# Start-up order of the row sums, a two-half scratch tile, new store groups, and the last row's tail moved to the vector engine

A Trainium2 kernel in raw Bass, reviewed for correctness before it was run.

## The reference

~~~python
import numpy as np
import jax
import jax.numpy as jnp
def _softmax(x, axis=-1):
    return jax.nn.softmax(x, axis=axis)
def _gelu(x):
    return jax.nn.gelu(x, approximate=True)
def _silu(x):
    return jax.nn.silu(x)
def _sigmoid(x):
    return jax.nn.sigmoid(x)
def _layernorm(x, axis=-1, eps=1e-05):
    m = jnp.mean(x, axis=axis, keepdims=True)
    v = jnp.var(x, axis=axis, keepdims=True)
    return (x - m) / jnp.sqrt(v + eps)
def _scatter_add(tgt, idx, src, axis=0):
    return tgt.at[idx].add(src)
def _segment_sum(src, seg, n):
    return jax.ops.segment_sum(src, seg, n)
kernel_name = 'mk_adj_resnorm_d1_adj_r2_9b4b28'
def setup_inputs(seed: int=0):
    np.random.seed(seed)
    _w = jnp.asarray
    def _rec_inputs():
        import jax
        import jax.numpy as jnp
        _gk = jax.random.key(seed)
        x = -0.0005207 + 1.001 * jax.random.normal(jax.random.fold_in(_gk, 1), (4096, 128), jnp.float32)
        _a = jax.random.bernoulli(jax.random.fold_in(_gk, 2), 0.000976562, (4096, 4096))
        _a = jnp.logical_or(_a, jnp.eye(4096, dtype=bool))
        _af = _a.astype(jnp.float32)
        _af = _af * jax.random.uniform(jax.random.fold_in(_gk, 3), (4096, 4096), jnp.float32, 0.05, 1)
        adj = _af
        return (x, adj)
    x, adj = _rec_inputs()
    def _L0_gnn_setup():
        import jax, jax.numpy as jnp
        import numpy as np
        N, IN_DIM, HID = (4096, 128, 128)
        def _gcn_layer(x, adj, W, b):
            d_inv_sqrt = (jnp.sum(adj, axis=1) + 1e-09) ** (-0.5)
            msg = d_inv_sqrt[:, None] * adj * d_inv_sqrt[None, :] @ x
            return jax.nn.relu(msg @ W + b)
        key = jax.random.key(seed)
        ks = jax.random.split(key, 9)
        feature_x = jax.random.normal(ks[0], (N, IN_DIM), dtype=jnp.float32)
        spatial_x = jax.random.normal(ks[1], (N, IN_DIM), dtype=jnp.float32)
        adj = jax.random.uniform(ks[2], (N, N), dtype=jnp.float32)
        s_in = 1.0 / np.sqrt(IN_DIM)
        s_hid = 1.0 / np.sqrt(2 * HID)
        W_f = jax.random.uniform(ks[3], (IN_DIM, HID), dtype=jnp.float32, minval=-s_in, maxval=s_in)
        b_f = jax.random.uniform(ks[4], (HID,), dtype=jnp.float32, minval=-s_in, maxval=s_in)
        W_s = jax.random.uniform(ks[5], (IN_DIM, HID), dtype=jnp.float32, minval=-s_in, maxval=s_in)
        b_s = jax.random.uniform(ks[6], (HID,), dtype=jnp.float32, minval=-s_in, maxval=s_in)
        W_att = jax.random.uniform(ks[7], (2 * HID, 1), dtype=jnp.float32, minval=-s_hid, maxval=s_hid)
        b_att = jax.random.uniform(ks[8], (1,), dtype=jnp.float32, minval=-s_hid, maxval=s_hid)
        return {'feature_x': feature_x, 'spatial_x': spatial_x, 'adj': adj, 'W_f': W_f, 'b_f': b_f, 'W_s': W_s, 'b_s': b_s, 'W_att': W_att, 'b_att': b_att}
    _L0_gnn_all = _L0_gnn_setup()
    _L0_gnn_in = {k: v for k, v in _L0_gnn_all.items() if k in ('spatial_x', 'W_f', 'b_f', 'W_s', 'b_s', 'W_att', 'b_att')}
    del _L0_gnn_all
    return {'x': x, 'adj': adj, 'L0_gnn_spatial_x': _L0_gnn_in['spatial_x'], 'L0_gnn_W_f': _L0_gnn_in['W_f'], 'L0_gnn_b_f': _L0_gnn_in['b_f'], 'L0_gnn_W_s': _L0_gnn_in['W_s'], 'L0_gnn_b_s': _L0_gnn_in['b_s'], 'L0_gnn_W_att': _L0_gnn_in['W_att'], 'L0_gnn_b_att': _L0_gnn_in['b_att']}
def reference(x, adj, L0_gnn_spatial_x, L0_gnn_W_f, L0_gnn_b_f, L0_gnn_W_s, L0_gnn_b_s, L0_gnn_W_att, L0_gnn_b_att):
    import jax
    import jax.numpy as jnp
    def _L0_gnn_ref(feature_x, spatial_x, adj, W_f, b_f, W_s, b_s, W_att, b_att):
        import jax, jax.numpy as jnp
        import numpy as np
        N, IN_DIM, HID = (4096, 128, 128)
        def _gcn_layer(x, adj, W, b):
            d_inv_sqrt = (jnp.sum(adj, axis=1) + 1e-09) ** (-0.5)
            msg = d_inv_sqrt[:, None] * adj * d_inv_sqrt[None, :] @ x
            return jax.nn.relu(msg @ W + b)
        H_f = _gcn_layer(feature_x, adj, W_f, b_f)
        H_s = _gcn_layer(spatial_x, adj, W_s, b_s)
        H_cat = jnp.concatenate([H_f, H_s], axis=1)
        attn = jax.nn.sigmoid(H_cat @ W_att + b_att)
        return attn * H_f + (1.0 - attn) * H_s
    x = _layernorm(x + _L0_gnn_ref(x, L0_gnn_spatial_x, adj, L0_gnn_W_f, L0_gnn_b_f, L0_gnn_W_s, L0_gnn_b_s, L0_gnn_W_att, L0_gnn_b_att), axis=-1)
    return x
_drawn_inputs = setup_inputs
def setup_inputs(seed=0):
    import zlib
    import numpy as np
    out = dict(_drawn_inputs(seed))
    spreads = {}
    factors = {'L0_gnn_b_f': 3.271, 'L0_gnn_b_s': 2.998, 'L0_gnn_W_att': 5.685}
    for name, (base, spread) in spreads.items():
        noise = np.random.default_rng([zlib.crc32(name.encode()), seed]).standard_normal(out[name].shape)
        drawn = base * np.exp(spread * noise) if base else spread * noise
        out[name] = jnp.asarray(drawn.astype(out[name].dtype))
    for name, factor in factors.items():
        out[name] = (out[name] * factor).astype(out[name].dtype)
    return out
~~~

## The kernel before

This version passed the check below.

~~~python
from contextlib import ExitStack
import concourse.bass as bass
from concourse import mybir
ALU = mybir.AluOpType
ACT = mybir.ActivationFunctionType
AX = mybir.AxisListType
F32 = mybir.dt.float32
F32R = mybir.dt.float32r
BF16 = mybir.dt.bfloat16
P = 128
Q = 4
B = P // Q
UNIT = 8
SLOTS = 3
SPLITS = 3
XB = 4
LEAD = 4
ROWS = 4
OUT_ROWS = 4
def build(nc, x, adj, sx, W_f, b_f, W_s, b_s, W_att, b_att, out):
    N, F = x.shape
    H = W_f.shape[1]
    H2 = 2 * H
    T = N // P
    CB = N // Q
    assert F == P and H == P and T == CB // B
    late = []
    for a in range(T // 2):
        late += [a] if a == T - 2 - a else [a, T - 2 - a]
    late = late[:T - 1]
    loads = [(1, r) for r in range(T)] + [(2, r) for r in late]
    units, first_unit, last_unit = [], [], []
    for n, (p, r) in enumerate(loads):
        first_unit.append(len(units))
        lo, hi = (0, r + 1) if p == 1 else (r + 1, T)
        for left in range((hi - lo + UNIT - 1) // UNIT, 0, -1):
            m = (hi - lo + left - 1) // left
            units.append((n, r, lo, m))
            lo += m
        last_unit.append(len(units) - 1)
    row_units = [range(first_unit[n], last_unit[n] + 1) for n in range(len(loads))]
    def pair_at(r):
        w = r + LEAD // 2
        return [w] if w < T // 2 else []
    def sums_after(k):
        n, r = units[k][:2]
        if loads[n][0] == 2:
            return []
        spread = {1: [4], 2: [2, 2], 3: [1, 1, 1], 4: [1, 1, 1, 1]}[len(row_units[n])]
        i = k - first_unit[n]
        sums = [(r, Q - 1)] if i == 0 and r > 0 and len(row_units[n - 1]) == 3 else []
        if r + 1 < T:
            sums += [(r + 1, c) for c in range(sum(spread[:i]), sum(spread[:i + 1]))]
        return sums
    def degrees_before(k):
        rows = []
        for r in range(1, T):
            one = first_unit[r] == last_unit[r]
            if k == (last_unit[r - 1] if one else last_unit[r] - 1 if len(row_units[r]) < 4 else last_unit[r] - 2):
                rows.append(r)
        return ([0] if k == 0 else []) + rows
    K2 = first_unit[T]
    def buffer(k):
        return k % 2 if k < K2 else (2, K2 % 2, 1 - K2 % 2)[(k - K2) % 3]
    def before_in_buffer(k):
        return max((j for j in range(max(0, k - 3), k) if buffer(j) == buffer(k)), default=None)
    def pieces(k):
        m = units[k][3]
        return [(0, UNIT // 2), (UNIT // 2, m)] if m > UNIT // 2 and k < K2 else [(0, m)]
    def piece_count(k, h):
        return 2 * k + (1 if h == 0 and len(pieces(k)) == 2 else 2)
    def due(k, lag):
        return [n for n in range(len(loads)) if last_unit[n] + lag == k]
    def finished(k, lag):
        return [n - (T - 1) for n in due(k, lag) if n >= T - 1]
    L_STORE = 1
    L_SUM, L_RELU, L_GATE, L_STATS, L_NORM = 2, 4, 6, 8, 9
    H_F, H_S, H_ALL = slice(0, H), slice(H, H2), slice(0, H2)
    Y_OUT, XS = slice(H2, H2 + F), slice(H2 + F, H2 + 2 * F)
    adj_v = adj.rearrange("(c r x) (q y) -> r q x c y", c=Q, x=B, q=Q)
    x_v = x.rearrange("(c r x) f -> c x r f", c=Q, x=B)
    sx_v = sx.rearrange("(c r x) f -> c x r f", c=Q, x=B)
    out_v = out.rearrange("(c r x) f -> c x r f", c=Q, x=B)
    bf_v = b_f.rearrange("(a h) -> a h", a=1).to_broadcast([P, H])
    bs_v = b_s.rearrange("(a h) -> a h", a=1).to_broadcast([P, H])
    watt_v = W_att.rearrange("h a -> a h").to_broadcast([P, H2])
    batt_v = b_att.rearrange("(a h) -> a h", a=1).to_broadcast([P, 1])
    with ExitStack() as ctx:
        def sb(name, shape, dt=F32):
            return ctx.enter_context(nc.sbuf_tensor(name, shape, dt))
        def ps(name, shape, dt=F32):
            return ctx.enter_context(nc.psum_tensor(name, shape, dt))
        def sem(name):
            return ctx.enter_context(nc.semaphore(name))
        Y = sb("Y", [P, T, 2 * H2], F32R)
        part = sb("part", [P, T, H2])
        xres = sb("xres", [P, T, F])
        sxs = sb("sxs", [P, 2, XB, F])
        raw = sb("raw", [P, SLOTS, Q, CB])
        Ah = sb("Ah", [P, SPLITS, UNIT * P], F32R)
        Al = sb("Al", [P, SPLITS, UNIT * P], F32R)
        xT = sb("xT", [P, 4 * P])
        junk = sb("junk", [P, CB], BF16)
        rs = sb("rs", [P, T, Q])
        degw = sb("degw", [P, P])
        degs = sb("degs", [P, T])
        D = sb("D", [P, T])
        ident = sb("ident", [P, P])
        same_x = sb("same_x", [P, P])
        ones = sb("ones", [P, 1])
        mhalf = sb("mhalf", [P, 1])
        epsc = sb("epsc", [P, 1])
        Wfs = sb("Wfs", [P, H2])
        bias = sb("bias", [P, H2])
        watt = sb("watt", [P, H2])
        batt = sb("batt", [P, 1])
        fin = sb("fin", [P, ROWS, 2 * H2])
        lg = sb("lg", [P, ROWS, 2])
        st6 = sb("st6", [P, 6])
        mv = sb("mv", [P, ROWS, 4])
        turned = ps("turned", [P, 3, UNIT * P])
        acc = ps("acc", [P, 2, 2 * H2])
        ps_x = turned[:, 2, 0:4 * P]
        ps_y = turned[:, 2, 4 * P:8 * P]
        raw_in = [sem(f"raw_in{i}") for i in range(SLOTS)]
        feat_in = [sem(f"feat_in{i}") for i in range(2)]
        weights_in = sem("weights_in")
        const_in = sem("const_in")
        pool_const = sem("pool_const")
        pool_step = sem("pool_step")
        turned_ok = sem("turned_ok")
        high_ok = sem("high_ok")
        low_ok = sem("low_ok")
        used = sem("used")
        rs_act = sem("rs_act")
        degw_ok = sem("degw_ok")
        deg_ok = sem("deg_ok")
        degs_ok = sem("degs_ok")
        D_ok = sem("D_ok")
        Yh_ok = sem("Yh_ok")
        Yl_ok = sem("Yl_ok")
        xT_ps = sem("xT_ps")
        xT_ok = sem("xT_ok")
        xw_ps = sem("xw_ps")
        xw_ok = sem("xw_ok")
        part_ok = sem("part_ok")
        base_ok = sem("base_ok")
        whole_ok = sem("whole_ok")
        sums_ok = sem("sums_ok")
        h_ok = sem("h_ok")
        relu_ok = sem("relu_ok")
        hw_ok = sem("hw_ok")
        logit_ok = sem("logit_ok")
        gate_ok = sem("gate_ok")
        dif_ok = sem("dif_ok")
        xs_ok = sem("xs_ok")
        gated_ok = sem("gated_ok")
        y_ok = sem("y_ok")
        stats_ok = sem("stats_ok")
        aggr_ok = sem("aggr_ok")
        vare_ok = sem("vare_ok")
        rstd_ok = sem("rstd_ok")
        norm_ok = sem("norm_ok")
        stored = sem("stored")
        block = ctx.enter_context(nc.Block())
        def raw_free(eng, n):
            if n < SLOTS:
                return
            p, r = loads[n - SLOTS]
            eng.wait_ge(turned_ok, 2 * (last_unit[n - SLOTS] + 1))
            if p == 1:
                eng.wait_ge(rs_act, Q * (r + 1))
        SYNC_QUADRANTS, ACT_QUADRANTS = (0, 1), (2, 3)
        def load_raw(eng, n, quadrants):
            p, r = loads[n]
            y0 = 0 if p == 1 else B * (r + 1)
            for q in quadrants:
                eng.dma_start(raw[B * q:B * (q + 1), n % SLOTS, :, y0:CB],
                              adj_v[r, q, :, :, y0:CB]).then_inc(raw_in[n % SLOTS], 16)
        def raw_here(eng, n):
            eng.wait_ge(raw_in[n % SLOTS], 16 * Q * (n // SLOTS + 1))
        def load_features(eng, m):
            if m >= 2:
                eng.wait_ge(xT_ps, XB // 2 * (m - 1))
            for c in range(Q):
                eng.dma_start(xres[B * c:B * (c + 1), XB * m:XB * (m + 1), :],
                              x_v[c, :, XB * m:XB * (m + 1), :]).then_inc(feat_in[m % 2], 16)
                eng.dma_start(sxs[B * c:B * (c + 1), m % 2, :, :],
                              sx_v[c, :, XB * m:XB * (m + 1), :]).then_inc(feat_in[m % 2], 16)
        stores, done = [], set()
        for j in range(T):
            r = loads[T - 1 + j][1]
            done.add(r)
            a = OUT_ROWS * (r // OUT_ROWS)
            if done >= set(range(a, a + OUT_ROWS)):
                stores.append((j + 1, a))
        @block.sync
        def _(sp):
            load_features(sp, 0)
            sp.dma_start(Wfs[:, 0:H], W_f).then_inc(weights_in, 16)
            sp.dma_start(Wfs[:, H:H2], W_s).then_inc(weights_in, 16)
            load_raw(sp, 0, SYNC_QUADRANTS)
            sp.dma_start(bias[:, 0:H], bf_v).then_inc(const_in, 16)
            sp.dma_start(bias[:, H:H2], bs_v).then_inc(const_in, 16)
            sp.dma_start(watt[:, :], watt_v).then_inc(const_in, 16)
            sp.dma_start(batt[:, :], batt_v).then_inc(const_in, 16)
            load_features(sp, 1)
            for n in range(1, len(loads)):
                raw_free(sp, n)
                load_raw(sp, n, SYNC_QUADRANTS)
                if n % 2 == 0 and n // 2 + 1 < T // XB:
                    load_features(sp, n // 2 + 1)
            for j, a in stores:
                sp.wait_ge(norm_ok, j)
                for c in range(Q):
                    sp.dma_start(out_v[c, :, a:a + OUT_ROWS, :],
                                 part[B * c:B * (c + 1), a:a + OUT_ROWS, 0:F]).then_inc(stored, 16)
            sp.wait_ge(stored, 16 * Q * len(stores))
        @block.tensor
        def _(pe):
            def turn_features(w, degrees):
                m = 2 * w // XB
                pe.wait_ge(feat_in[m % 2], 32 * Q * (m // 2 + 1))
                if w >= 1:
                    pe.wait_ge(xT_ok, w)
                if degrees:
                    pe.wait_ge(degs_ok, degrees)
                for i in range(2):
                    t = 2 * w + i
                    pe.transpose(ps_x[:, 2 * i * P:(2 * i + 1) * P], xres[:, t, :], ident[:, :])
                    tr = pe.transpose(ps_x[:, (2 * i + 1) * P:(2 * i + 2) * P], sxs[:, m % 2, t % XB, :],
                                      ident[:, :])
                tr.then_inc(xT_ps, 1)
            def xw(w):
                pe.wait_ge(xT_ok, w + 1)
                if w >= 1:
                    pe.wait_ge(xw_ok, w)
                for i in range(4):
                    mm = pe.matmul(ps_y[:, i * P:(i + 1) * P], xT[:, i * P:(i + 1) * P],
                                   Wfs[:, (i % 2) * H:(i % 2 + 1) * H], start=True, stop=True)
                mm.then_inc(xw_ps, 1)
            def degree(r, pairs):
                pe.wait_ge(degw_ok, r + 1)
                pe.wait_ge(xT_ok, pairs)
                if r >= 1:
                    pe.wait_ge(degs_ok, r)
                pe.matmul(ps_x[:, 0:1], degw[:, :], ones[:, :], start=True, stop=True).then_inc(deg_ok, 1)
            def multiply(k, first, last):
                n, r, lo, m = units[k]
                for i in range(m):
                    t = lo + i
                    for h, (a, b) in enumerate(pieces(k)):
                        if i == a:
                            pe.wait_ge(low_ok, piece_count(k, h))
                    if t == r:
                        pe.wait_ge(Yl_ok, r + 1)
                    pe.matmul(acc[:, n % 2, 0:H2], Ah[:, k % SPLITS, i * P:(i + 1) * P], Y[:, t, 0:H2],
                              start=(first and i == 0), stop=False)
                    pe.matmul(acc[:, n % 2, 0:H2], Ah[:, k % SPLITS, i * P:(i + 1) * P], Y[:, t, H2:2 * H2],
                              start=False, stop=False)
                    mm = pe.matmul(acc[:, n % 2, 0:H2], Al[:, k % SPLITS, i * P:(i + 1) * P],
                                   Y[:, t, 0:H2], start=False, stop=(last and i == m - 1))
                mm.then_inc(used, 1)
            pe.wait_ge(pool_const, 1)
            pe.wait_ge(weights_in, 16 * 2)
            for w in range(LEAD // 2):
                turn_features(w, 0)
                xw(w)
            pairs, degrees = LEAD // 2, 0
            for n, (p, r) in enumerate(loads):
                if p == 1 and r >= 1:
                    for w in pair_at(r - 1):
                        xw(w)
                if 2 <= n < T + 1:
                    pe.wait_ge(part_ok, n - 1)
                elif n >= T + 1:
                    pe.wait_ge(sums_ok, n - T)
                for k in row_units[n]:
                    if p == 1 and k == last_unit[n]:
                        for w in pair_at(r):
                            turn_features(w, degrees)
                            pairs = w + 1
                    for d in degrees_before(k):
                        degree(d, pairs)
                        degrees = d + 1
                    multiply(k, k == first_unit[n], k == last_unit[n])
        @block.vector
        def _(dve):
            def turn(k, h):
                n, r, lo, m = units[k]
                i, j = pieces(k)[h]
                if k == first_unit[n] and h == 0:
                    raw_here(dve, n)
                old = before_in_buffer(k)
                if old is not None:
                    dve.wait_ge(high_ok, old + 1)
                    dve.wait_ge(low_ok, piece_count(old, min(h if len(pieces(k)) > 1 else 1,
                                                             len(pieces(old)) - 1)))
                if k == K2:
                    dve.wait_ge(xT_ok, T // 2)
                    dve.wait_ge(degs_ok, T)
                src = raw[:, n % SLOTS, :, (lo + i) * B:(lo + j) * B].rearrange("p c (t y) -> p t c y", y=B)
                dst = turned[:, buffer(k), i * P:j * P].rearrange("p (t c x) -> p t c x", c=Q, x=B)
                dve.transpose(dst, src).then_inc(turned_ok, 3 - len(pieces(k)))
            def low(k, h):
                i, j = pieces(k)[h]
                if h == 0:
                    dve.wait_ge(high_ok, k + 1)
                    if k >= SPLITS:
                        dve.wait_ge(used, k - SPLITS + 1)
                dve.tensor_tensor(Al[:, k % SPLITS, i * P:j * P], turned[:, buffer(k), i * P:j * P],
                                  Ah[:, k % SPLITS, i * P:j * P],
                                  ALU.subtract).then_inc(low_ok, 3 - len(pieces(k)))
            def xw_out(w):
                dve.wait_ge(xw_ps, w + 1)
                dve.tensor_copy(part[:, 2 * w:2 * w + 2, :],
                                ps_y.rearrange("p (t h) -> p t h", t=2)).then_inc(xw_ok, 1)
            def take_degrees(r):
                dve.wait_ge(deg_ok, r + 1)
                dve.tensor_scalar(degs[:, r:r + 1], ps_x[:, 0:1], 1e-9, None,
                                  ALU.add).then_inc(degs_ok, 1)
            def store_part(n):
                dve.wait_ge(used, last_unit[n] + 1)
                dve.wait_ge(Yl_ok, n + 1)
                dve.scalar_tensor_tensor(out=part[:, n, :], in0=acc[:, n % 2, 0:H2], scalar=D[:, n:n + 1],
                                         in1=bias[:, :], op0=ALU.mult, op1=ALU.add).then_inc(part_ok, 1)
            def stats(j):
                dve.wait_ge(y_ok, j + 1)
                if j >= 1:
                    dve.wait_ge(aggr_ok, j)
                dve.bn_stats(st6[:, :], fin[:, j % ROWS, Y_OUT]).then_inc(stats_ok, 1)
                dve.wait_ge(stats_ok, j + 1)
                dve.bn_aggr(mv[:, j % ROWS, 0:2], st6[:, :]).then_inc(aggr_ok, 1)
            def normalise(j):
                r = loads[T - 1 + j][1]
                dve.wait_ge(rstd_ok, j + 1)
                dve.tensor_scalar(part[:, r, 0:F], fin[:, j % ROWS, Y_OUT], mv[:, j % ROWS, 0:1], mv[:, j % ROWS, 3:4],
                                  ALU.subtract, ALU.mult).then_inc(norm_ok, 1)
            def beside(k):
                for n in due(k, L_STORE):
                    if n < T - 1:
                        store_part(n)
                for j in finished(k, L_NORM):
                    normalise(j)
                for j in finished(k, L_STATS):
                    stats(j)
            for w in range(LEAD // 2):
                xw_out(w)
            dve.wait_ge(const_in, 16 * 4)
            for k, (n, r, lo, m) in enumerate(units):
                p = loads[n][0]
                if p == 2:
                    turn(k, 0)
                    beside(k - 1)
                    for h in range(len(pieces(k - 1))):
                        low(k - 1, h)
                    continue
                for h in range(2):
                    if h < len(pieces(k)):
                        turn(k, h)
                    if k >= 1 and h < len(pieces(k - 1)):
                        low(k - 1, h)
                if k >= 1:
                    beside(k - 1)
                if p == 1 and k == (last_unit[n] - 1 if len(row_units[n]) > 3 else last_unit[n]):
                    take_degrees(r)
                if p == 1 and k == last_unit[n]:
                    if r >= 1:
                        for w in pair_at(r - 1):
                            xw_out(w)
            low(len(units) - 1, 0)
            for k in range(len(units) - 1, len(units) + L_NORM):
                beside(k)
        @block.scalar
        def _(act):
            junk_writes = [0, 0]
            def junk_free():
                if junk_writes[0]:
                    act.wait_ge(rs_act, junk_writes[0])
                if junk_writes[1]:
                    act.wait_ge(logit_ok, junk_writes[1])
            def high(k):
                m = units[k][3]
                act.wait_ge(turned_ok, 2 * (k + 1))
                if k >= SPLITS:
                    act.wait_ge(used, k - SPLITS + 1)
                act.activation(Ah[:, k % SPLITS, 0:m * P], turned[:, buffer(k), 0:m * P],
                               ACT.Copy).then_inc(high_ok, 1)
            def row_sum(r, c):
                raw_here(act, r)
                junk_free()
                junk_writes[0] += 1
                act.activation(junk[:, 0:CB], raw[:, r % SLOTS, c, :], ACT.Copy,
                               accum_out=rs[:, r, c:c + 1]).then_inc(rs_act, 1)
            def xT_out(w):
                act.wait_ge(xT_ps, w + 1)
                if w >= 1:
                    act.wait_ge(xw_ps, w)
                act.activation(xT[:, :], ps_x, ACT.Copy).then_inc(xT_ok, 1)
            def evacuate(j):
                n = T - 1 + j
                r = loads[n][1]
                act.wait_ge(used, last_unit[n] + 1)
                act.wait_ge(D_ok, r + 1)
                if j >= ROWS:
                    act.wait_ge(norm_ok, j - ROWS + 1)
                act.activation(fin[:, j % ROWS, H_ALL], acc[:, n % 2, 0:H2], ACT.Copy,
                               scale=D[:, r:r + 1]).then_inc(sums_ok, 1)
            def relu(j):
                act.wait_ge(h_ok, j + 1)
                act.activation(fin[:, j % ROWS, H_ALL], fin[:, j % ROWS, H_ALL], ACT.Relu).then_inc(relu_ok, 1)
            def gate(j):
                act.wait_ge(hw_ok, j + 1)
                junk_free()
                junk_writes[1] += 1
                act.activation(junk[:, 0:H2], fin[:, j % ROWS, H_ALL], ACT.Copy,
                               accum_out=lg[:, j % ROWS, 0:1]).then_inc(logit_ok, 1)
                act.wait_ge(logit_ok, j + 1)
                act.activation(lg[:, j % ROWS, 1:2], lg[:, j % ROWS, 0:1], ACT.Sigmoid,
                               bias=batt[:, :]).then_inc(gate_ok, 1)
            def beside(k):
                for j in finished(k, L_GATE):
                    gate(j)
                for j in finished(k, L_RELU):
                    relu(j)
                for j in finished(k, L_SUM):
                    evacuate(j)
            for n in range(SLOTS):
                load_raw(act, n, ACT_QUADRANTS)
            for w in range(LEAD // 2):
                xT_out(w)
            act.wait_ge(const_in, 16 * 4)
            for k, (n, r, lo, m) in enumerate(units):
                p = loads[n][0]
                if k == 0:
                    for c in range(Q):
                        row_sum(0, c)
                high(k)
                for d, c in sums_after(k):
                    row_sum(d, c)
                if p == 1:
                    if k == last_unit[n]:
                        for w in pair_at(r):
                            xT_out(w)
                if k == last_unit[n] and n + SLOTS < len(loads):
                    raw_free(act, n + SLOTS)
                    load_raw(act, n + SLOTS, ACT_QUADRANTS)
                beside(k)
            for k in range(len(units), len(units) + L_NORM):
                beside(k)
        @block.gpsimd
        def _(pool):
            def degree_weights(r):
                pool.wait_ge(rs_act, Q * (r + 1))
                if r >= 1:
                    pool.wait_ge(deg_ok, r)
                pool.tensor_tensor(degw[:, :].rearrange("p (c x) -> p c x", c=Q), same_v,
                                   rs[:, r, :].unsqueeze(2).to_broadcast([P, Q, B]),
                                   ALU.mult).then_inc(degw_ok, 1)
            def root(r):
                pool.wait_ge(degs_ok, r + 1)
                pool.tensor_tensor(D[:, r:r + 1], degs[:, r:r + 1], mhalf[:, :],
                                   ALU.pow).then_inc(D_ok, 1)
            def split_y(r):
                pool.wait_ge(xw_ok, r // 2 + 1)
                pool.wait_ge(D_ok, r + 1)
                d = D[:, r:r + 1].to_broadcast([P, H2])
                pool.tensor_tensor(Y[:, r, 0:H2], part[:, r, :], d, ALU.mult).then_inc(Yh_ok, 1)
                pool.wait_ge(Yh_ok, r + 1)
                pool.tensor_tensor(part[:, r, :], part[:, r, :], d, ALU.mult).then_inc(whole_ok, 1)
                pool.wait_ge(whole_ok, r + 1)
                pool.tensor_tensor(Y[:, r, H2:2 * H2], part[:, r, :], Y[:, r, 0:H2],
                                   ALU.subtract).then_inc(Yl_ok, 1)
            def add_base(j):
                r = loads[T - 1 + j][1]
                pool.wait_ge(sums_ok, j + 1)
                if j == 0:
                    pool.wait_ge(base_ok, 1)
                else:
                    pool.wait_ge(part_ok, r + 1)
                pool.tensor_tensor(fin[:, j % ROWS, H_ALL], fin[:, j % ROWS, H_ALL], part[:, r, :],
                                   ALU.add).then_inc(h_ok, 1)
            def weigh(j):
                r = loads[T - 1 + j][1]
                f = fin[:, j % ROWS, :]
                pool.wait_ge(relu_ok, j + 1)
                pool.tensor_tensor(f[:, Y_OUT], f[:, H_F], f[:, H_S], ALU.subtract).then_inc(dif_ok, 1)
                pool.tensor_tensor(f[:, XS], xres[:, r, :], f[:, H_S], ALU.add).then_inc(xs_ok, 1)
                pool.wait_ge(dif_ok, j + 1)
                pool.wait_ge(xs_ok, j + 1)
                pool.tensor_tensor(f[:, H_ALL], f[:, H_ALL], watt[:, :], ALU.mult).then_inc(hw_ok, 1)
            def join(j):
                f = fin[:, j % ROWS, :]
                pool.wait_ge(gate_ok, j + 1)
                pool.wait_ge(dif_ok, j + 1)
                pool.tensor_tensor(f[:, Y_OUT], f[:, Y_OUT], lg[:, j % ROWS, 1:2].to_broadcast([P, F]),
                                   ALU.mult).then_inc(gated_ok, 1)
                pool.wait_ge(gated_ok, j + 1)
                pool.wait_ge(xs_ok, j + 1)
                pool.tensor_tensor(f[:, Y_OUT], f[:, Y_OUT], f[:, XS], ALU.add).then_inc(y_ok, 1)
            def deviation(j):
                pool.wait_ge(aggr_ok, j + 1)
                pool.tensor_tensor(mv[:, j % ROWS, 2:3], mv[:, j % ROWS, 1:2], epsc[:, :], ALU.add).then_inc(vare_ok, 1)
                pool.wait_ge(vare_ok, j + 1)
                pool.tensor_tensor(mv[:, j % ROWS, 3:4], mv[:, j % ROWS, 2:3], mhalf[:, :],
                                   ALU.pow).then_inc(rstd_ok, 1)
            same_v = same_x[:, :].rearrange("p (g d) -> p g d", g=Q)
            pool.memset(ident[:, :], 0.0).then_inc(pool_step, 1)
            pool.memset(same_x[:, :], 0.0).then_inc(pool_step, 1)
            pool.memset(ones[:, :], 1.0).then_inc(pool_step, 1)
            pool.memset(mhalf[:, :], -0.5).then_inc(pool_step, 1)
            pool.memset(epsc[:, :], 1e-5).then_inc(pool_step, 1)
            pool.wait_ge(pool_step, 5)
            pool.affine_select(out=ident[:, :], in_=ident[:, :], compare_op=ALU.not_equal, fill=1.0,
                               base=0, pattern=[[-1, P]], channel_multiplier=1).then_inc(pool_const, 1)
            for g in range(Q):
                pool.affine_select(out=same_v, in_=same_v, compare_op=ALU.not_equal, fill=1.0,
                                   base=-B * g, pattern=[[0, Q], [-1, B]],
                                   channel_multiplier=1).then_inc(pool_step, 1)
                pool.wait_ge(pool_step, 6 + g)
            for r in range(T):
                degree_weights(r)
                root(r)
                split_y(r)
            pool.wait_ge(const_in, 16 * 4)
            pool.wait_ge(Yl_ok, T)
            pool.tensor_copy(part[:, T - 1, :], bias[:, :]).then_inc(base_ok, 1)
            for k in range(last_unit[T - 1], len(units) + L_NORM):
                for j in finished(k, L_STATS):
                    deviation(j)
                for j in finished(k, L_GATE):
                    join(j)
                for j in finished(k, L_RELU):
                    weigh(j)
                for j in finished(k, L_SUM):
                    add_base(j)
_INS = ["x", "adj", "L0_gnn_spatial_x", "L0_gnn_W_f", "L0_gnn_b_f", "L0_gnn_W_s", "L0_gnn_b_s",
        "L0_gnn_W_att", "L0_gnn_b_att"]
def kernel(**inputs):
    import numpy as np
    import concourse.bacc as bacc
    from concourse.bass_utils import run_bass_kernel_spmd
    nc = bacc.Bacc("TRN2", target_bir_lowering=False, num_devices=1)
    arrays, args = {}, []
    for name in _INS:
        a = np.ascontiguousarray(inputs[name])
        arrays[f"in_{name}"] = a
        args.append(nc.dram_tensor(f"in_{name}", a.shape, F32, kind="ExternalInput").ap())
    args.append(nc.dram_tensor("out", arrays["in_x"].shape, F32, kind="ExternalOutput").ap())
    build(nc, *args)
    return run_bass_kernel_spmd(nc, [arrays], core_ids=[0]).results[0]["out"]
~~~

## The change

The change shortens both ends of the kernel. At the start, adjacency rows 0 and 1 are loaded and summed on the scalar engine before the main loop, and the throw-away output of the summing activations gets two halves so that two sums can be in flight. At the end, the add, weigh and join steps of the last finished row run on the vector engine, which is idle by then, instead of GpSimd. The output stores are regrouped, with one-row and three-row edge groups, so that the rows finishing last share one store.

~~~diff
--- before.py
+++ after.py
@@ -50,14 +50,14 @@
         i = k - first_unit[n]
         sums = [(r, Q - 1)] if i == 0 and r > 0 and len(row_units[n - 1]) == 3 else []
         if r + 1 < T:
             sums += [(r + 1, c) for c in range(sum(spread[:i]), sum(spread[:i + 1]))]
-        return sums
+        return [(d, c) for d, c in sums if d > 1]
     def degrees_before(k):
         rows = []
         for r in range(1, T):
             one = first_unit[r] == last_unit[r]
-            if k == (last_unit[r - 1] if one else last_unit[r] - 1 if len(row_units[r]) < 4 else last_unit[r] - 2):
+            if k == (last_unit[r - 1] if one else last_unit[r] - (1 if len(row_units[r]) < 4 else 2)):
                 rows.append(r)
         return ([0] if k == 0 else []) + rows
     K2 = first_unit[T]
     def buffer(k):
@@ -99,9 +99,9 @@
         raw = sb("raw", [P, SLOTS, Q, CB])
         Ah = sb("Ah", [P, SPLITS, UNIT * P], F32R)
         Al = sb("Al", [P, SPLITS, UNIT * P], F32R)
         xT = sb("xT", [P, 4 * P])
-        junk = sb("junk", [P, CB], BF16)
+        junk = sb("junk", [P, 2, CB], BF16)
         rs = sb("rs", [P, T, Q])
         degw = sb("degw", [P, P])
         degs = sb("degs", [P, T])
         D = sb("D", [P, T])
@@ -186,21 +186,21 @@
                 eng.dma_start(xres[B * c:B * (c + 1), XB * m:XB * (m + 1), :],
                               x_v[c, :, XB * m:XB * (m + 1), :]).then_inc(feat_in[m % 2], 16)
                 eng.dma_start(sxs[B * c:B * (c + 1), m % 2, :, :],
                               sx_v[c, :, XB * m:XB * (m + 1), :]).then_inc(feat_in[m % 2], 16)
+        groups = [range(max(0, a), min(T, a + OUT_ROWS)) for a in range(1 - OUT_ROWS, T, OUT_ROWS)]
         stores, done = [], set()
         for j in range(T):
-            r = loads[T - 1 + j][1]
-            done.add(r)
-            a = OUT_ROWS * (r // OUT_ROWS)
-            if done >= set(range(a, a + OUT_ROWS)):
-                stores.append((j + 1, a))
+            done.add(loads[T - 1 + j][1])
+            for group in groups:
+                if done >= set(group) and loads[T - 1 + j][1] in group:
+                    stores.append((j + 1, group[0], group[-1] + 1))
         @block.sync
         def _(sp):
+            load_raw(sp, 0, SYNC_QUADRANTS)
             load_features(sp, 0)
             sp.dma_start(Wfs[:, 0:H], W_f).then_inc(weights_in, 16)
             sp.dma_start(Wfs[:, H:H2], W_s).then_inc(weights_in, 16)
-            load_raw(sp, 0, SYNC_QUADRANTS)
             sp.dma_start(bias[:, 0:H], bf_v).then_inc(const_in, 16)
             sp.dma_start(bias[:, H:H2], bs_v).then_inc(const_in, 16)
             sp.dma_start(watt[:, :], watt_v).then_inc(const_in, 16)
             sp.dma_start(batt[:, :], batt_v).then_inc(const_in, 16)
@@ -209,14 +209,41 @@
                 raw_free(sp, n)
                 load_raw(sp, n, SYNC_QUADRANTS)
                 if n % 2 == 0 and n // 2 + 1 < T // XB:
                     load_features(sp, n // 2 + 1)
-            for j, a in stores:
+            for j, a, b in stores:
                 sp.wait_ge(norm_ok, j)
                 for c in range(Q):
-                    sp.dma_start(out_v[c, :, a:a + OUT_ROWS, :],
-                                 part[B * c:B * (c + 1), a:a + OUT_ROWS, 0:F]).then_inc(stored, 16)
+                    sp.dma_start(out_v[c, :, a:b, :],
+                                 part[B * c:B * (c + 1), a:b, 0:F]).then_inc(stored, 16)
             sp.wait_ge(stored, 16 * Q * len(stores))
+        def add_base(eng, j):
+            r = loads[T - 1 + j][1]
+            eng.wait_ge(sums_ok, j + 1)
+            if j == 0:
+                eng.wait_ge(base_ok, 1)
+            else:
+                eng.wait_ge(part_ok, r + 1)
+            eng.tensor_tensor(fin[:, j % ROWS, H_ALL], fin[:, j % ROWS, H_ALL], part[:, r, :],
+                              ALU.add).then_inc(h_ok, 1)
+        def weigh(eng, j):
+            r = loads[T - 1 + j][1]
+            f = fin[:, j % ROWS, :]
+            eng.wait_ge(relu_ok, j + 1)
+            eng.tensor_tensor(f[:, Y_OUT], f[:, H_F], f[:, H_S], ALU.subtract).then_inc(dif_ok, 1)
+            eng.tensor_tensor(f[:, XS], xres[:, r, :], f[:, H_S], ALU.add).then_inc(xs_ok, 1)
+            eng.wait_ge(dif_ok, j + 1)
+            eng.wait_ge(xs_ok, j + 1)
+            eng.tensor_tensor(f[:, H_ALL], f[:, H_ALL], watt[:, :], ALU.mult).then_inc(hw_ok, 1)
+        def join(eng, j):
+            f = fin[:, j % ROWS, :]
+            eng.wait_ge(gate_ok, j + 1)
+            eng.wait_ge(dif_ok, j + 1)
+            eng.tensor_tensor(f[:, Y_OUT], f[:, Y_OUT], lg[:, j % ROWS, 1:2].to_broadcast([P, F]),
+                              ALU.mult).then_inc(gated_ok, 1)
+            eng.wait_ge(gated_ok, j + 1)
+            eng.wait_ge(xs_ok, j + 1)
+            eng.tensor_tensor(f[:, Y_OUT], f[:, Y_OUT], f[:, XS], ALU.add).then_inc(y_ok, 1)
         @block.tensor
         def _(pe):
             def turn_features(w, degrees):
                 m = 2 * w // XB
@@ -333,18 +360,24 @@
                 dve.bn_aggr(mv[:, j % ROWS, 0:2], st6[:, :]).then_inc(aggr_ok, 1)
             def normalise(j):
                 r = loads[T - 1 + j][1]
                 dve.wait_ge(rstd_ok, j + 1)
-                dve.tensor_scalar(part[:, r, 0:F], fin[:, j % ROWS, Y_OUT], mv[:, j % ROWS, 0:1], mv[:, j % ROWS, 3:4],
-                                  ALU.subtract, ALU.mult).then_inc(norm_ok, 1)
+                dve.tensor_scalar(part[:, r, 0:F], fin[:, j % ROWS, Y_OUT], mv[:, j % ROWS, 0:1],
+                                  mv[:, j % ROWS, 3:4], ALU.subtract, ALU.mult).then_inc(norm_ok, 1)
             def beside(k):
                 for n in due(k, L_STORE):
                     if n < T - 1:
                         store_part(n)
                 for j in finished(k, L_NORM):
                     normalise(j)
                 for j in finished(k, L_STATS):
                     stats(j)
+                if T - 1 in finished(k, L_GATE):
+                    join(dve, T - 1)
+                if T - 1 in finished(k, L_RELU):
+                    weigh(dve, T - 1)
+                if T - 1 in finished(k, L_SUM):
+                    add_base(dve, T - 1)
             for w in range(LEAD // 2):
                 xw_out(w)
             dve.wait_ge(const_in, 16 * 4)
             for k, (n, r, lo, m) in enumerate(units):
@@ -361,25 +394,27 @@
                     if k >= 1 and h < len(pieces(k - 1)):
                         low(k - 1, h)
                 if k >= 1:
                     beside(k - 1)
-                if p == 1 and k == (last_unit[n] - 1 if len(row_units[n]) > 3 else last_unit[n]):
+                if k == (last_unit[n] - 1 if len(row_units[n]) > 3 else last_unit[n]):
                     take_degrees(r)
-                if p == 1 and k == last_unit[n]:
-                    if r >= 1:
-                        for w in pair_at(r - 1):
-                            xw_out(w)
+                if k == last_unit[n] and r >= 1:
+                    for w in pair_at(r - 1):
+                        xw_out(w)
             low(len(units) - 1, 0)
             for k in range(len(units) - 1, len(units) + L_NORM):
                 beside(k)
         @block.scalar
         def _(act):
-            junk_writes = [0, 0]
-            def junk_free():
-                if junk_writes[0]:
-                    act.wait_ge(rs_act, junk_writes[0])
-                if junk_writes[1]:
-                    act.wait_ge(logit_ok, junk_writes[1])
+            junk_turn, junk_last = [0], [None, None]
+            def junk_for(semaphore, count):
+                h = junk_turn[0] % 2
+                junk_turn[0] += 1
+                if junk_last[h]:
+                    act.wait_ge(*junk_last[h])
+                junk_last[h] = (semaphore, count)
+                return junk[:, h, :]
+            sums_made = [0]
             def high(k):
                 m = units[k][3]
                 act.wait_ge(turned_ok, 2 * (k + 1))
                 if k >= SPLITS:
@@ -387,11 +422,10 @@
                 act.activation(Ah[:, k % SPLITS, 0:m * P], turned[:, buffer(k), 0:m * P],
                                ACT.Copy).then_inc(high_ok, 1)
             def row_sum(r, c):
                 raw_here(act, r)
-                junk_free()
-                junk_writes[0] += 1
-                act.activation(junk[:, 0:CB], raw[:, r % SLOTS, c, :], ACT.Copy,
+                sums_made[0] += 1
+                act.activation(junk_for(rs_act, sums_made[0]), raw[:, r % SLOTS, c, :], ACT.Copy,
                                accum_out=rs[:, r, c:c + 1]).then_inc(rs_act, 1)
             def xT_out(w):
                 act.wait_ge(xT_ps, w + 1)
                 if w >= 1:
@@ -410,11 +444,9 @@
                 act.wait_ge(h_ok, j + 1)
                 act.activation(fin[:, j % ROWS, H_ALL], fin[:, j % ROWS, H_ALL], ACT.Relu).then_inc(relu_ok, 1)
             def gate(j):
                 act.wait_ge(hw_ok, j + 1)
-                junk_free()
-                junk_writes[1] += 1
-                act.activation(junk[:, 0:H2], fin[:, j % ROWS, H_ALL], ACT.Copy,
+                act.activation(junk_for(logit_ok, j + 1)[:, 0:H2], fin[:, j % ROWS, H_ALL], ACT.Copy,
                                accum_out=lg[:, j % ROWS, 0:1]).then_inc(logit_ok, 1)
                 act.wait_ge(logit_ok, j + 1)
                 act.activation(lg[:, j % ROWS, 1:2], lg[:, j % ROWS, 0:1], ACT.Sigmoid,
                                bias=batt[:, :]).then_inc(gate_ok, 1)
@@ -424,25 +456,26 @@
                 for j in finished(k, L_RELU):
                     relu(j)
                 for j in finished(k, L_SUM):
                     evacuate(j)
-            for n in range(SLOTS):
-                load_raw(act, n, ACT_QUADRANTS)
+            load_raw(act, 0, ACT_QUADRANTS)
+            load_raw(act, 1, ACT_QUADRANTS)
+            for c in range(Q):
+                row_sum(0, c)
+            load_raw(act, 2, ACT_QUADRANTS)
             for w in range(LEAD // 2):
                 xT_out(w)
+            for c in range(Q):
+                row_sum(1, c)
             act.wait_ge(const_in, 16 * 4)
             for k, (n, r, lo, m) in enumerate(units):
                 p = loads[n][0]
-                if k == 0:
-                    for c in range(Q):
-                        row_sum(0, c)
                 high(k)
                 for d, c in sums_after(k):
                     row_sum(d, c)
-                if p == 1:
-                    if k == last_unit[n]:
-                        for w in pair_at(r):
-                            xT_out(w)
+                if p == 1 and k == last_unit[n]:
+                    for w in pair_at(r):
+                        xT_out(w)
                 if k == last_unit[n] and n + SLOTS < len(loads):
                     raw_free(act, n + SLOTS)
                     load_raw(act, n + SLOTS, ACT_QUADRANTS)
                 beside(k)
@@ -470,38 +503,12 @@
                 pool.tensor_tensor(part[:, r, :], part[:, r, :], d, ALU.mult).then_inc(whole_ok, 1)
                 pool.wait_ge(whole_ok, r + 1)
                 pool.tensor_tensor(Y[:, r, H2:2 * H2], part[:, r, :], Y[:, r, 0:H2],
                                    ALU.subtract).then_inc(Yl_ok, 1)
-            def add_base(j):
-                r = loads[T - 1 + j][1]
-                pool.wait_ge(sums_ok, j + 1)
-                if j == 0:
-                    pool.wait_ge(base_ok, 1)
-                else:
-                    pool.wait_ge(part_ok, r + 1)
-                pool.tensor_tensor(fin[:, j % ROWS, H_ALL], fin[:, j % ROWS, H_ALL], part[:, r, :],
-                                   ALU.add).then_inc(h_ok, 1)
-            def weigh(j):
-                r = loads[T - 1 + j][1]
-                f = fin[:, j % ROWS, :]
-                pool.wait_ge(relu_ok, j + 1)
-                pool.tensor_tensor(f[:, Y_OUT], f[:, H_F], f[:, H_S], ALU.subtract).then_inc(dif_ok, 1)
-                pool.tensor_tensor(f[:, XS], xres[:, r, :], f[:, H_S], ALU.add).then_inc(xs_ok, 1)
-                pool.wait_ge(dif_ok, j + 1)
-                pool.wait_ge(xs_ok, j + 1)
-                pool.tensor_tensor(f[:, H_ALL], f[:, H_ALL], watt[:, :], ALU.mult).then_inc(hw_ok, 1)
-            def join(j):
-                f = fin[:, j % ROWS, :]
-                pool.wait_ge(gate_ok, j + 1)
-                pool.wait_ge(dif_ok, j + 1)
-                pool.tensor_tensor(f[:, Y_OUT], f[:, Y_OUT], lg[:, j % ROWS, 1:2].to_broadcast([P, F]),
-                                   ALU.mult).then_inc(gated_ok, 1)
-                pool.wait_ge(gated_ok, j + 1)
-                pool.wait_ge(xs_ok, j + 1)
-                pool.tensor_tensor(f[:, Y_OUT], f[:, Y_OUT], f[:, XS], ALU.add).then_inc(y_ok, 1)
             def deviation(j):
                 pool.wait_ge(aggr_ok, j + 1)
-                pool.tensor_tensor(mv[:, j % ROWS, 2:3], mv[:, j % ROWS, 1:2], epsc[:, :], ALU.add).then_inc(vare_ok, 1)
+                pool.tensor_tensor(mv[:, j % ROWS, 2:3], mv[:, j % ROWS, 1:2], epsc[:, :],
+                                   ALU.add).then_inc(vare_ok, 1)
                 pool.wait_ge(vare_ok, j + 1)
                 pool.tensor_tensor(mv[:, j % ROWS, 3:4], mv[:, j % ROWS, 2:3], mhalf[:, :],
                                    ALU.pow).then_inc(rstd_ok, 1)
             same_v = same_x[:, :].rearrange("p (g d) -> p g d", g=Q)
@@ -528,13 +535,16 @@
             for k in range(last_unit[T - 1], len(units) + L_NORM):
                 for j in finished(k, L_STATS):
                     deviation(j)
                 for j in finished(k, L_GATE):
-                    join(j)
+                    if j < T - 1:
+                        join(pool, j)
                 for j in finished(k, L_RELU):
-                    weigh(j)
+                    if j < T - 1:
+                        weigh(pool, j)
                 for j in finished(k, L_SUM):
-                    add_base(j)
+                    if j < T - 1:
+                        add_base(pool, j)
 _INS = ["x", "adj", "L0_gnn_spatial_x", "L0_gnn_W_f", "L0_gnn_b_f", "L0_gnn_W_s", "L0_gnn_b_s",
         "L0_gnn_W_att", "L0_gnn_b_att"]
 def kernel(**inputs):
     import numpy as np
~~~

## The check

The check is the build for the chip, then a run in the instruction-level simulator with its race detector on. The run must end, and the outputs must be finite and agree with the reference within bounds. The ways it can end:

A. it passes
B. a data race: two accesses to the same memory (SBUF, PSUM or DRAM) that nothing orders, a PSUM bank conflict among them
C. a semaphore race: a wait that different increments can meet, or an increment or clear that is not ordered with a wait and can change what the wait sees
D. deadlock or hang: instructions wait on each other for ever, whether the build finds the cycle, the simulator stops, or the run times out
E. NaN or inf turns up in an output or on the way
F. wrong values: finite, but they differ from the reference by more than the check allows
G. a read of memory that was never written or still holds another tile's data, or an access out of bounds
H. the build refuses the kernel: no space, an operand or instruction that the hardware rules do not allow, or a check of the builder such as low-precision accumulation
I. the chip stops the program with an error

## The review, before the run

Numbers used: T=32, phase 1 has 80 units, phase 2 has 76, U=156. `late` ends with rows 14, 16, 15, so j=29, 30, 31 have last units U-5, U-3, U-1.

**Semaphores now raised by two engines (highest risk).** `h_ok`, `dif_ok`, `xs_ok`, `hw_ok`, `gated_ok` and `y_ok` take increments 1..31 from GpSimd and number 32 from the vector engine.
- `h_ok`: the scalar engine at U+1 runs gate(29), relu(30), evacuate(31). `add_base(dve, 31)` waits `sums_ok` 32, so its increment follows relu(30)'s wait for 31.
- `hw_ok`: at U+3 gate(30) precedes relu(31). `weigh(dve, 31)` waits `relu_ok` 32, so it follows the wait for 31.
- `gated_ok`, `y_ok`: the vector engine's stats(30) at U+5 waits `y_ok` 31 and stands before `join(dve, T - 1)` in `beside`. GpSimd's join(30) is over by then.
- `dif_ok`, `xs_ok`: GpSimd's join(30) waits for 31 while the vector engine may already be raising 32. The 31 GpSimd increments were already observed by weigh(30), whose `hw_ok` leads through gate(30) and relu(31) to the vector engine. All increments are therefore totally ordered, and the late one cannot satisfy the wait in place of an earlier one. This place deserves the least trust, because a stricter detector could object.

**Deadlock at the tail.** The vector engine blocks at U+1 on evacuate(31), which needs `norm_ok` 28. normalise(27) runs at U-1, earlier in its own order. gate(29) and relu(30) need GpSimd steps of U-1. normalise(28) at U+1 needs deviation(28) at U, fed by stats(28) at U. join(31) at U+5 needs gate(31), fed by weigh(31) at U+3. No cycle.

**Deadlock at the start.** The scalar engine sums row 0, runs xT_out(0) and xT_out(1), sums row 1, then runs high(0). raw 0..2 load without a wait (`if n < SLOTS: return`). `xT_out` needs only the tensor engine's transposes and xw(0). degree(0) and degree(1) sit before multiply(0), and their sums now arrive earlier than before. No cycle.

**Row sums.** `d > 1` removes exactly the four sums of row 1 that `sums_after` gave at row 0. Order stays row-major and the total stays 128, so `rs_act >= Q*(r+1)` in `raw_free` and `degree_weights` still means rows 0..r.

**`junk`.** `junk_for` waits for the semaphore and count of the same half's previous writer. `sums_made` is raised before the call, so the count is right, and the wait is emitted before the activation. When gates start, the halves hold counts 127 and 128 of `rs_act`. Neighbouring `rs` columns are disjoint bytes.

**SBUF space.** The large tiles come to 211,968 bytes per partition, `degs` and `D` add 256, and the seven small tiles padded to 32 bytes add 256: 212,480. The Trainium skill's SBUF page gives about 208 KiB usable, 212,992 bytes. It fits by about 0.5 KiB, which is tight.

**Last row's data.** `fin` slot 3 is free by `norm_ok` 28. `part[:, 15, :]` is covered by `part_ok` 16. `watt` is covered by the vector engine's `const_in` wait. `lg` is covered by `gate_ok` 32, and its earlier GpSimd readers are covered by stats(29). In-place products wait on `dif_ok` and `xs_ok`.

**Stores.** The groups are [0], [1..4], …, [25..28], [29..31]: nine, covering 0..31 once. Each fires when its last member is normalised, the final one at 32 for rows 13..16. The last wait is 16·4·9=576, matching 36 DMAs.

**PSUM.** Accesses to `ps_x`, `ps_y`, `turned` and `acc` keep their waits (`xT_ok`, `degs_ok`, `xw_ok`, `used`). No new reader touches a bank.

**Equivalent rewrites.** The `degrees_before` expression is unchanged in value. Dropping `p == 1` on the vector engine is safe after the `continue`.

**Numerics.** The same fp32 operations run on another engine.

Chances: A 0.83, B 0.03, C 0.06, D 0.02, E 0.005, F 0.01, G 0.01, H 0.03, I 0.005.

Forecast: A.

## The result

The version passed the check.

## Which parts matter

Each of these was run through the same check:

- the change without its part at lines 441 to 536 (from `if p == 1:`) of the kernel before: failed with a data race ("RaceCondition: Single-core race (core 0) / READ(fin) without proper synchronization with prior op WRITE(fin) which is Pool instruction #419, but this READ is only synchronized with Pool instructions through #413. / Prior Instruction I-8297 :  PL TensorTensor wait:S[part_ok]>=16 out=[dt.float32@fin_set+1536:[[2048, 128], [1, 256]]] in=[dt.float32@fin_set+1536:[[2048, 128], [1, 256]], dt.float32@part_set+3840:[[8192, 128], [1, 256]]] op=AluOpType.add  update:S[h_ok]++1")

## Why

**What the omitted part did.** The run that keeps the old lines 441 to 536 (an equivalent scalar-engine test and Pool's code for the last steps) decides most. There the vector engine already runs `add_base(dve, T - 1)`, while Pool still has its own `add_base(j)` for every row and no `if j < T - 1:`. The last row's steps are therefore on both engines.

The race report can be counted out. Pool waits on `part_ok` only in `add_base`, and 16 = r+1 gives r=15. `fin_set+1536` is 3·512, slot 3. `part_set+3840` is 15·256, row 15. Row 15 finishes last, as j=31, and 31 % 4 = 3. The named write is Pool's `add_base(31)`.

The report does not name the reader. In code order, Pool's instructions just before `add_base(31)` are three of weigh(30) and two of join(29), and before those the `ALU.pow` of deviation(28). If the report's index counts only such instructions, #413 is that `pow`. The vector engine learns of it through `dve.wait_ge(rstd_ok, j + 1)` in normalise(28), which stands just before its own `add_base`. That points to the vector engine's `add_base(31)` as reader. A count of all such Pool instructions in the code, waits left out, gives 414 rather than 419, so an offset of five is unexplained and this stays an inference.

**Who owns the last row now.** With the three `if j < T - 1:` guards, only the vector engine touches `fin` slot 3 in those steps. The evacuation is ordered by `eng.wait_ge(sums_ok, j + 1)`, the relu by `eng.wait_ge(relu_ok, j + 1)`, the gate by `eng.wait_ge(gate_ok, j + 1)`. Evacuation into the reused slot waits for `norm_ok` 28.

**Shared semaphores.** Six semaphores take 1..31 from Pool and 32 from the vector engine. The check accepted this, and the code shows an order for each.
- `h_ok`: on the scalar engine relu(30) comes before evacuate(31) at U+1, so 31 is seen before 32 is made. Calling evacuate first would lose that order on the scalar engine, but the vector engine's `rstd_ok` wait in normalise(28) would still put 32 after Pool's 31 (not run).
- `dif_ok`, `xs_ok`, `hw_ok`: relu(31) follows gate(30), which waits for `hw_ok` 31, which follows both waits in weigh(30). Pool's join(30) waits for `dif_ok` and `xs_ok` 31 again and may do so after 32 is made; all 31 of Pool's increments have landed by then.
- `gated_ok`, `y_ok`: at U+5 `stats(j)` for j=30 stands before `join(dve, T - 1)` in `beside`. With join first, its increment would be unordered with join(30), so waits for 31 could be met by the wrong increment (not run).

**Scratch and row sums.** `junk_for` waits for the last writer of the same half before the activation. `return [(d, c) for d, c in sums if d > 1]` drops the four early sums of row 1 that are now made before the loop, so `rs_act` still reaches 128 in row order. Without the filter, four extra increments would let `rs_act >= Q*(r+1)` pass early for later rows (not run).

**Start.** The scalar engine's row sums come before high(0). They wait for raw loads issued without a free-slot wait, since `if n < SLOTS: return`. `xT_out` needs only early transposes and xw(0). No cycle exists, and the run ended.

**Stores.** There are nine groups of four DMAs, so 36·16 = 576 matches the last wait.

**Space.** The build accepted the larger `junk`. The margin of about 0.5 KiB in the review is a hand count.

**Not settled.** No run leaves out the other parts. Whether the partial version would also meet a semaphore race is unknown, because the data race was reported first. The evidence says nothing about speed.

## On a chip

No run on a chip is shown, so agreement on silicon and the gain in time at both ends are open. The Trainium skill's VectorE page says the pipeline drain does not make a same-engine read-after-write safe; the code puts waits such as `eng.wait_ge(gated_ok, j + 1)` between the moved steps, which answers that rule by reading only.

## The review in hindsight

The forecast was right. The deciding step was the section on semaphores: with the unit numbers of the last rows (U-5, U-3, U-1) given above it, it placed the deciding waits on their trips and showed for all six shared semaphores that increment 32 follows 31. It also caught that the order inside the vector engine's `beside`, stats(30) before join(31), is what orders `y_ok` and `gated_ok`.

There is one gap. The review states that the semaphores take "increments 1..31 from GpSimd" without quoting the three `if j < T - 1:` lines that make it true. The run with that part left out fails precisely because Pool's copy of the last row comes back. Naming those guards, and noting that both engines would otherwise update `fin` slot 3, would have pointed to the part that carries the correctness of the move. The review ranked the shared semaphores as the highest risk of the version as written; in the run without the guards, the report is a data race on `fin`.

The other sections, on junk halves, row-sum counts, the start order, stores and space, agree with the pass.

## What to carry to other kernels

When a step moves from one engine to another for one trip of a loop, check that the old engine's call is removed for exactly that trip: the run with Pool's guard left out failed with a race on the tile that both engines updated. When one semaphore then takes increments from two engines, find the chain that puts the new engine's increment after all of the old engine's increments. Such a chain often runs through the order of calls inside a per-step helper, so read that order as part of the synchronisation.
